# Two-layer graph attention, causal attention and a routed mixture of experts

A Trainium2 kernel in Tile, and a series of changes to it. Each change is traced through the code, then its result is given.

The kernel handles N = 625 tokens as T = 5 tiles of R = 125 rows: two graph-attention layers, a causal attention block, and a layer with E = 8 experts of which each token takes one. Normalized token rows are scattered into `xg` by expert and rank, and the residual sums are scattered into `xr` together with an int32 token index kept in the last column of `xid`. A first step works on 128 rows of expert `first_e` while routing is still being finished, and a `For_i` loop then walks a table of blocks. The matrix engine writes PSUM, the vector and scalar engines evacuate it, and results go to `out` by an indirect scatter that skips indices above N - 1. The framework orders accesses by the bytes they touch, while `add_manual_dep`, `issue_after` and `manual_schedule` add order and `declare_no_dep` removes it.

## The inputs

The reference program's inputs, by name, type and shape:

~~~text
x: float32 [625, 768]
src: int32 [20000]
dst: int32 [20000]
L0_gnn_W1: float32 [768, 1024]
L0_gnn_a_src1: float32 [4, 256]
L0_gnn_a_dst1: float32 [4, 256]
L0_gnn_b1: float32 [1024]
L0_gnn_g1: float32 [1024]
L0_gnn_be1: float32 [1024]
L0_gnn_Wr1: float32 [768, 1024]
L0_gnn_br1: float32 [1024]
L0_gnn_W2: float32 [1024, 768]
L0_gnn_a_src2: float32 [1, 768]
L0_gnn_a_dst2: float32 [1, 768]
L0_gnn_b2: float32 [768]
L0_gnn_g2: float32 [768]
L0_gnn_be2: float32 [768]
L0_gnn_Wr2: float32 [1024, 768]
L0_gnn_br2: float32 [768]
L0_ffn_ln1_g: float32 [768]
L0_ffn_ln1_b: float32 [768]
L0_ffn_ln2_g: float32 [768]
L0_ffn_ln2_b: float32 [768]
L0_ffn_Wq: float32 [12, 768, 64]
L0_ffn_Wk: float32 [12, 768, 64]
L0_ffn_Wv: float32 [12, 768, 64]
L0_ffn_Wp: float32 [768, 768]
L0_ffn_bp: float32 [768]
L0_ffn_Wg: float32 [768, 8]
L0_ffn_W1: float32 [8, 768, 3072]
L0_ffn_b1: float32 [8, 3072]
L0_ffn_W2: float32 [8, 3072, 768]
L0_ffn_b2: float32 [8, 768]
~~~

## The kernel

This version passes the check below. Parts that the changes do not touch are left out, as marked.

~~~python
from contextlib import ExitStack, nullcontext
import concourse.bass as bass
import concourse.tile as tile
from concourse import mybir
from concourse.bass import ds
from concourse.masks import make_identity
from concourse._compat import with_exitstack
F32 = mybir.dt.float32
F16 = mybir.dt.float16
BF16 = mybir.dt.bfloat16
I32 = mybir.dt.int32
U32 = mybir.dt.uint32
AF = mybir.ActivationFunctionType
OP = mybir.AluOpType
AX = mybir.AxisListType
PSUM = bass.MemoryType.PSUM
DRAM = bass.MemoryType.DRAM
N = 625
R = 125
T = N // R
XR = 120
D = 768
KD = D // 128
HC = 1024
KH = HC // 128
HEADS, HID = 4, 256
NE = 20000
EJ = NE // R
GJ = 4
G = EJ // GJ
GE = R * GJ
MAXIN = 126
SH = -(-N // 3)
FIELD = 256.0
SH2 = (N + 1) // 2
FIELD2 = 4096.0
PART = 16
ROUND = 12582912.0
H, HS = 12, 64
E, DF = 8, 3072
B = 128
NS = E + N // B
AHEAD = 24
WARM = 20
FILL = 28
SHUFFLE = (0, 3, 2, 4, 1, 5, 6, 7)
Q = 32
U = B // Q + 1
TA = 3
RE = 640
NR = E * RE + 2 * B
FC = 1024
NFC = DF // FC
NK = DF // 128
BH = E * NK // 2
BLK = FC // 128
NEG = -1.0e30
EPS = 1e-5
ORDER = mybir.DependencyInfo(mybir.DependencyClass.Sync, mybir.DependencyReason.DATA)
# ... lines 60 to 62 left out
def gnn_moe_kernel(ctx: ExitStack, tc: tile.TileContext, p, out):
    nc = tc.nc
    const = ctx.enter_context(tc.tile_pool(name="const", bufs=1))
    keep = ctx.enter_context(tc.tile_pool(name="keep", bufs=1))
    small = ctx.enter_context(tc.tile_pool(name="small", bufs=4))
    dram = ctx.enter_context(tc.tile_pool(name="dram", bufs=1, space=DRAM))
    early = ctx.enter_context(ExitStack())
    wp = early.enter_context(tc.tile_pool(name="wp", bufs=4))
    xg = dram.tile([NR, D], F32, name="xg")
    xr = dram.tile([NR, D + 1], F32, name="xr")
    xid_all = keep.tile([128, T, D + 1], F32, name="xid")
    xid = xid_all[:R]
    x = xid[:, :, :D]
    bT_all = keep.tile([128, E * NK], F32, name="bT_all")
    nc.gpsimd.iota(xid.bitcast(I32)[:, :, D:D + 1].rearrange("p t o -> p (t o)"),
                   pattern=[[R, T]], base=0, channel_multiplier=1)
    def wload(name, k, n, src):
        w = wp.tile([128, 3072], F32, tag="w", name=name)
# ... lines 81 to 90 left out
    ident = const.tile([128, 128], F32, name="ident")
    make_identity(nc, ident)
    eps = const.tile([128, 1], F32, name="eps")
    nc.vector.memset(eps, EPS)
    eps2 = const.tile([128, 1], F32, name="eps2")
    nc.vector.memset(eps2, EPS * EPS)
    nc.scalar.activation(small.tile([R, 1], F32, name="sd"), eps[:R], AF.Sqrt)
    before32 = const.tile([R, R], F32, name="before32")
# ... lines 99 to 101 left out
    before = const.tile([R, R], BF16, name="before")
    nc.vector.tensor_copy(before, before32)
    ones = const.tile([R, R], BF16, name="ones")
    nc.vector.memset(ones, 1.0)
    idr = ident[:R, :R]
    def norm_stats(a, n):
        st = small.tile([R, 2, 6], F32, name="st")
        for i in range(2):
            nc.vector.bn_stats(st[:, i, :], a[:, i * (n // 2):(i + 1) * (n // 2)])
        mv = small.tile([R, 2], F32, name="mv")
        nc.vector.bn_aggr(mv, st.rearrange("p a b -> p (a b)"))
        sd = small.tile([R, 1], F32, name="sd")
        nc.scalar.activation(sd, mv[:, 1:2], AF.Sqrt, bias=eps[:R])
        rs = small.tile([R, 1], F32, name="rstd")
# ... lines 116 to 126 left out
    with tc.tile_pool(name="gnn", bufs=1) as gp:
        C = gp.tile([R, T, N], F32, name="C")
        yT = gp.tile([128, T * D], F32, tag="yT", name="yT")[:, :KD * N]
        yT = yT.rearrange("p (k n) -> p k n", k=KD)
        xl = gp.tile([R, T, HC], F32, tag="xl", name="xl1")
        rows = gp.tile([R, HEADS, N], F32, tag="rows", name="rows1")
        al = gp.tile([R, 2, T, HEADS], F32, tag="al", name="al1")
        def load_bc(tag, v, n, eng=nc.gpsimd):
            b = gp.tile([B, D if tag == "bc4" else HC], F32, tag=tag, name=tag)
            eng.dma_start(b[:, :n], row_bcast(v, n))
            return b[:R, :n]
        def residual(t):
            pr = gp.tile([R, HC], F32, name="pr", bufs=3)
            def half(i, pp):
                for c in range(KD):
                    nc.tensor.matmul(pp[:R, :], yT[:, c, cols(t)], part(wr1, KD, c, i, 512),
                                     start=(c == 0), stop=(c == KD - 1))
                return pr[:, i * 512:(i + 1) * 512]
            return pr, half
        def raised(rows, al, t, h):
            z = gp.tile([R, N], F32, name="z", bufs=4)
            nc.scalar.activation(z, rows[:, h, :], AF.Identity, bias=al[:, 1, t, h:h + 1])
            return z
        def leaky(z):
            nc.vector.scalar_tensor_tensor(z, z, 0.2, z, op0=OP.mult, op1=OP.max)
            return z
        def lifted(rows, al, t, h):
            return leaky(raised(rows, al, t, h))
        with tc.tile_pool(name="oneh", bufs=12) as op_, \
                tc.tile_pool(name="cps", bufs=1, space=PSUM) as cps_, \
                tc.tile_pool(name="pps", bufs=3, space=PSUM) as pps:
            bb = []
            flat = op_.tile([2 * G, GE + MAXIN], F32, name="flat", bufs=1)
# ... lines 160 to 179 left out
            for i in range(2):
                bb.append(op_.tile([BH, 128], F32, name=f"bb{i}", bufs=1))
                nc.sync.dma_start(bb[i], p["L0_ffn_b1"].rearrange("e (k p) -> (e k) p", p=128)
                                  [i * BH:(i + 1) * BH, :])
            def etile(shape, name, dtype=F32):
                return op_.tile([R] + shape, dtype, name=name, bufs=1)
# ... lines 186 to 196 left out
            cps = cps_.tile([R, T, 512], F32, name="cps")
            counting = ExitStack()
            ah = counting.enter_context(tc.tile_pool(name="ahead", bufs=AHEAD))
# ... lines 200 to 206 left out
            def step(n, at, on_act):
                o = ah.tile([R, n], F16, name=f"step{n}", bufs=2 if n > R + SH else None)
# ... lines 209 to 213 left out
            def target(n, at, weight):
                o = ah.tile([R, n], F16, name=f"oh{n}", bufs=2 if n > R else None)
# ... lines 216 to 240 left out
            pt = pps.tile([128, 512], F32, tag="p1", name="pt")
# ... lines 242 to 245 left out
            pt0 = pps.tile([128, 512], F32, tag="p1", name="pt0")
# ... lines 247 to 257 left out
            def deviation(t):
                st = small.tile([R, 2, 6], F32, name="st")
                for i in range(2):
                    nc.vector.bn_stats(st[:, i, :], x[:, t, i * (D // 2):(i + 1) * (D // 2)])
                mv = small.tile([R, 2], F32, name="mv")
                nc.vector.bn_aggr(mv, st.rearrange("p a b -> p (a b)"))
                sd = small.tile([R, 1], F32, name="sd")
                nc.scalar.activation(sd, mv[:, 1:2], AF.Sqrt, bias=eps[:R])
                return mv, sd
            def normalized(t, mv, sd):
                rs = small.tile([R, 1], F32, name="rstd")
                nc.vector.reciprocal(rs, sd)
                y = op_.tile([R, D], F32, name="y", bufs=2)
# ... lines 271 to 277 left out
            tli = op_.tile([1, G], I32, name="tli", bufs=1)
# ... lines 279 to 296 left out
            def overlaps():
# ... lines 298 to 302 left out
                cnti = op_.tile([1, T - 1], I32, name="cnti", bufs=1)
# ... lines 304 to 314 left out
            oki = op_.tile([1, 1], I32, name="oki", bufs=1)
            def examine():
                nc.vector.tensor_copy(flat[:G, GE:], ahead)
                bad = op_.tile([G, 2], F32, name="bad", bufs=1)
                for i, (d, op) in enumerate(((1, OP.is_gt), (MAXIN, OP.is_equal))):
                    m = op_.tile([G, GE], F32, name="wrong", bufs=1)
# ... lines 321 to 323 left out
                one32 = op_.tile([G, 1], F32, name="one32", bufs=1)
                nc.vector.memset(one32, 1.0)
                ptot = pps.tile([128, 512], F32, tag="p1", name="ptot")
# ... lines 327 to 330 left out
            def turn_y(y, t):
# ... lines 332 to 335 left out
                for k in range(0, KD, 3):
                    tp = pps.tile([128, 4, 128], F32, tag="p1", name="tpy")
# ... lines 338 to 341 left out
            def project1(t, i, pp=None, c0=0, c1=KD):
                if pp is None:
                    pp = pps.tile([128, 512], F32, tag="p1", name="pp1")
# ... lines 345 to 350 left out
            def residual1(i):
                pp = pps.tile([128, 512], F32, tag="p1", name="ppr")
                o = res[0][1](i, pp)
                return lambda: nc.scalar.copy(o, pp[:R, :])
            def dots(t):
                for h in range(HEADS):
                    c = slice(h * HID, (h + 1) * HID)
                    for k, b in enumerate((bs, bd)):
                        junk = op_.tile([R, HID], F32, name="junk", bufs=2)
# ... lines 360 to 362 left out
            def spread(t):
                tp = pps.tile([128, 4, 128], F32, tag="p1", name="tpa1")
# ... lines 365 to 370 left out
            def expert_biases():
                tb = pps.tile([128, 512], F32, tag="p1", name="tb")
# ... lines 373 to 377 left out
            def prepare(n):
                for g in [g for _, g in zip(range(n), groups)]:
                    waiting.append((g, [pair(*(a[:, g, j:j + 1] for a in (past, upper, drel)),
                                             j < GJ - 1 or g > 4 and g % 2 == 1)
                                        for j in range(GJ)]))
# ... lines 383 to 453 left out
            ah = counting.enter_context(tc.tile_pool(name="decode", bufs=T))
            def decode(t):
                s = ah.tile([R, SH + 1], F32, name="s")
                nc.scalar.copy(s, cps[:, t, :SH + 1])
                yield
                d = ah.tile([R, SH], F32, name="d")
# ... lines 460 to 473 left out
            def decode2(t):
                d = ah.tile([R, SH2], F32, name="d2", bufs=2)
                nc.scalar.copy(d, cps[:, t, 1:SH2 + 1])
                nc.vector.tensor_tensor(d, cps[:, t, :SH2], d, op=OP.subtract)
                hi = ah.tile([R, SH2], F32, name="hi2", bufs=2)
# ... lines 479 to 504 left out
            nc.scalar.activation(small.tile([R, 1], F32, name="sd"), eps[:R], AF.Exp)
# ... lines 506 to 533 left out
        sx = right.enter_context(tc.tile_pool(name="sx", bufs=1, side="right", reuse_waits="tile"))
        l1g = load_vector(sx.tile([B, D], F32, tag="xa", name="l1g"), p["L0_ffn_ln1_g"])
        l1b = load_vector(sx.tile([B, D + 1], F32, tag="ra", name="l1b")[:, :D], p["L0_ffn_ln1_b"])
        norms = keep.tile([R, T, 4], F32, name="norms")
        with tc.tile_pool(name="gw", bufs=2, reuse_waits="tile") as gw, \
                tc.tile_pool(name="gps", bufs=2, space=PSUM, reuse_waits="tile") as ps, \
                tc.tile_pool(name="hps", bufs=2, space=PSUM, reuse_waits="tile") as hps:
            def psum_half():
                return hps.tile([128, 512], F32, name="ph")
            def turn(dst, src, k, t):
                tp = ps.tile([128, 8, 128], F32, tag="p2", name="tp")
                for i in range(k):
                    nc.tensor.transpose(tp[:, i, :R], src[:, i * 128:(i + 1) * 128], idr)
                nc.scalar.copy(dst[:, :, cols(t)], tp[:, :k, :R])
            class Messages:
                def __init__(self, t, heads):
                    self.t, self.heads = t, heads
                    self.neg = gw.tile([R, N], F32, name="neg", bufs=1)
                    nc.vector.tensor_scalar(self.neg, C[:, t, :], 0.0, NEG, op0=OP.is_equal,
                                            op1=OP.mult)
                    self.tot = small.tile([R, HEADS], F32, name="tot")
                    self.z, self.zT, self.agg = {}, {}, None
                def peak(self, h, z):
                    m = small.tile([R, 2], F32, name="m")
                    nc.vector.tensor_tensor_reduce(z, z, self.neg, scale=1.0, scalar=-3.0e38,
                                                   op0=OP.add, op1=OP.max, accum_out=m[:, 0:1])
                    nc.vector.tensor_scalar_mul(m[:, 1:2], m[:, 0:1], -1.0)
                    nc.scalar.activation(z, z, AF.Exp, bias=m[:, 1:2])
                def mass(self, h, z):
                    self.weighed = nc.vector.scalar_tensor_tensor(
                        z, z, 1.0, C[:, self.t, :], op0=OP.mult, op1=OP.mult,
                        accum_out=self.tot[:, h:h + 1])
                    self.z[h] = z
                def weigh(self, h, rows, al):
                    z = lifted(rows, al, self.t, h)
                    self.peak(h, z)
                    self.mass(h, z)
                def turn(self, h):
                    tp = ps.tile([128, 8, 128], F32, tag="p2", name="tpz")
                    z = self.z.pop(h)
                    for s in range(T):
                        nc.tensor.transpose(tp[:R, s, :R], z[:, cols(s)], idr)
                    self.zT[h] = gw.tile([R, T, R], F32, name="zT")
                    nc.scalar.copy(self.zT[h], tp[:R, :T, :R])
                def gather(self, h, pieces, xl, tag="acc"):
                    if self.agg is None:
                        self.agg = ps.tile([128, 8, 128] if tag == "p2" else [128, 1024], F32,
# ... lines 581 to 588 left out
                def inverse(self):
                    inv = small.tile([R, HEADS], F32, name="inv")
# ... lines 591 to 600 left out
            h1T = gw.tile([128, KH, N], F32, name="h1T", bufs=1)
            msgs = {0: Messages(0, HEADS)}
            for h in range(HEADS + 1):
                if h < HEADS:
                    msgs[0].peak(h, leaky(zs[h]))
                if h:
                    msgs[0].mass(h - 1, zs[h - 1])
            def project_residual(t):
                res[t] = residual(t)
                phs = [psum_half() for i in range(2)]
                for i, ph in enumerate(phs[::-1] if t == 1 else phs):
                    o = res[t][1](i, ph)
                    nc.vector.tensor_add(o, ph[:R, :], br1[:, i * 512:(i + 1) * 512])
            def messages(t, between=None):
                this, then = msgs[t], None
                if t + 1 < T:
                    then = msgs[t + 1] = Messages(t + 1, HEADS)
                for h in range(HEADS):
                    this.turn(h)
                    if then and t == 0 and h == 0:
                        with tc.issue_after(this.weighed.ins):
                            then.weigh(h, rows, al)
                    elif then:
                        then.weigh(h, rows, al)
                    if h:
                        this.gather(h - 1, [((h - 1) * HID, (h - 1) * HID, HID)], xl)
                if between is not None:
                    turn(h1T, between, KH, t - 1)
                h = HEADS - 1
                this.gather(h, [(h * HID, h * HID, HID)], xl)
                inv = this.inverse()
                hw = gw.tile([R, HC], F32, tag="hw", name="hw1")
                for h in range(HEADS):
                    c = slice(h * HID, (h + 1) * HID)
                    nc.vector.scalar_tensor_tensor(hw[:, c], this.agg[:R, c], inv[:, h:h + 1],
                                                   b1[:, c], op0=OP.mult, op1=OP.add)
                norm_affine(hw, hw, HC, g1, be1)
                nc.vector.scalar_tensor_tensor(hw, hw, 0.0, res.pop(t)[0], op0=OP.max, op1=OP.add)
                return hw
            def project(t):
                for i in range(2):
                    ph = psum_half()
                    for c in range(KH):
                        nc.tensor.matmul(ph[:R, :384], h1T[:, c, cols(t)], part(w2, KH, c, i, 384),
                                         start=(c == 0), stop=(c == KH - 1))
                    nc.scalar.copy(xl2[:, t, i * 384:(i + 1) * 384], ph[:R, :384])
                for s, b in enumerate((as2, ad2)):
                    junk = gw.tile([R, HC], F32, tag="hw", name="junk")
                    nc.vector.scalar_tensor_tensor(junk[:, :D], xl2[:, t, :], 1.0, b, op0=OP.mult,
                                                   op1=OP.mult, accum_out=al2[:, s, t, 0:1])
# ... lines 651 to 662 left out
            xl2 = gp.tile([128, T * D], F32, tag="yT", name="xl2")[:R]
            xl2 = xl2.rearrange("p (t d) -> p t d", t=T)
            al2 = gp.tile([R, 2, T, HEADS], F32, name="al2")
# ... lines 666 to 670 left out
            nc.scalar.activation(small.tile([R, 1], F32, name="sd"), eps[:R], AF.Exp)
# ... lines 672 to 686 left out
            rows2 = gp.tile([R, HEADS, N], F32, tag="rows", name="rows2")
            tp = ps.tile([128, 8, 128], F32, tag="p2", name="tpa")
# ... lines 689 to 694 left out
            def finish2(t):
                m = msgs.pop(t)
                inv = m.inverse()
                hw = gw.tile([R, HC], F32, tag="hw", name="hw2")
# ... lines 699 to 726 left out
    pos = [keep.tile([R, 1], I32, name=f"pos{t}") for t in range(T)]
    nblk = keep.tile([1, 1], I32, name="nblk")
    table = keep.tile([1, 2, NS + 1], I32, name="table")
    first = keep.tile([1, 1], I32, name="first")
    sxt = right.enter_context(tc.tile_pool(name="sxt", bufs=1, side="right", reuse_waits="tile"))
    xaT = sxt.tile([128, KD, B], F32, name="xaT")
    pool, SP, PE = mybir.EngineType.Pool, mybir.EngineType.SP, mybir.EngineType.PE
    rt = ctx.enter_context(ExitStack())
    ap = rt.enter_context(tc.tile_pool(name="rt", bufs=1, side="right", reuse_waits="tile"))
    with tc.tile_pool(name="att", bufs=1, reuse_waits="tile") as a1, \
            tc.tile_pool(name="aw", bufs=3, reuse_waits="tile") as aw, \
            tc.tile_pool(name="aps", bufs=2, space=PSUM, reuse_waits="tile") as ps:
        bp, l2g, l2b = (load_vector(ap.tile([B, D], F32, tag=n, name=n), p["L0_ffn_" + m])
                        for n, m in (("bp", "bp"), ("l2g", "ln2_g"), ("l2b", "ln2_b")))
        wg = ap.tile([128, KD, E], F32, name="wg")
        nc.gpsimd.dma_start(wg, p["L0_ffn_Wg"].rearrange("(k p) e -> p k e", p=128))
        zt = ap.tile([B, D + 1], F32, tag="zt", name="zt")
        nc.vector.memset(zt[:, :D], 0.0)
        nc.gpsimd.iota(zt.bitcast(I32)[:, D:D + 1], pattern=[[0, 1]], base=N, channel_multiplier=0)
        def head_weights(name, w, which=(0, 1)):
            got = []
            for i in which:
                t_ = wp.tile([128, 3072], F32, tag="w", name=f"{name}{i}")
# ... lines 750 to 756 left out
        def turn(dst, src, k, t):
            for a in range(0, k, 3):
                tp = ps.tile([128, 512], F32, tag="tp", name="tp")
                for i in range(3):
                    nc.tensor.transpose(tp[:, i * R:(i + 1) * R],
                                        src[:, (a + i) * 128:(a + i + 1) * 128], idr)
                nc.scalar.copy(dst[:, a:a + 3, cols(t)],
                               tp[:, :3 * R].rearrange("p (k t) -> p k t", k=3))
        xx = ap.tile([R, T, D], F32, name="xx")
        hT = ap.tile([128, KD, N], F32, tag="xT", name="hT")
# ... lines 767 to 770 left out
        def first_norm(t):
            st = small.tile([R, 2, 6], F32, name="st1")
# ... lines 773 to 779 left out
            hw = aw.tile([R, D], F32, tag="eT0" if t % 2 else "e", name="h", bufs=1)
# ... lines 781 to 788 left out
        xa = sx.tile([B, D], F32, tag="xa", name="xa")
        ra = sx.tile([B, D + 1], F32, tag="ra", name="ra")
        later = a1.tile([R, N], F32, name="later")
# ... lines 792 to 794 left out
        v = a1.tile([R, T, D], F32, name="v")
        w = head_weights("L0_ffn_Wv", p["L0_ffn_Wv"])
        for t in range(T):
            for i in range(2):
                pp = ps.tile([128, 512], F32, tag="p1", name="pv")
# ... lines 800 to 812 left out
        for i in range(2):
            wpj.append(a1.tile([128, KD, 384], F32, name=f"wpj{i}"))
# ... lines 815 to 817 left out
        for buf, w in ((xg, D), (xr, D + 1)):
            v_ = buf.rearrange("(p b) d -> p b d", b=nb)
            for b in range(0, nb, 8):
                n = min(8, nb - b)
                s = nc.sync.dma_start(v_[:, b:b + n, :], zt[:, None, :w].to_broadcast([B, n, w]))
                tc.add_manual_dep(s.ins, v_done.ins.name, ORDER)
        h2 = ap.tile([R, T, D], F32, tag="xT", name="h2")
        lg = ap.tile([R, T, E], F32, name="lg")
        aT = a1.tile([128, KD, N], F32, tag="aT", name="aT")
        qk = {}
        def queries_keys(j):
            i, c0 = j // 3, (j % 3) * 128
            qk[j] = [aw.tile([128, N], F32, name=n, bufs=2) for n in ("qT", "kT")]
            for dst, w, scale in ((qk[j][0], wq[i], D ** -0.5), (qk[j][1], wk[i], 1.0)):
                for a, b in ((0, SH2), (SH2, N)):
                    pp = ps.tile([128, 512], F32, tag="p1", name="pq")
# ... lines 834 to 848 left out
        def scores(j, part):
            bank = places(part, 512)
            qT, kT = qk[j]
            sc = [ps.tile([128, 1024], F32, tag="sc", name="sc")[:R] for h in range(2)]
# ... lines 853 to 861 left out
        def weigh(j, part, apart=False, sc=None):
            at, bank = places(part), places(part, 512)
            if sc is None:
                sc = scores(j, part)
            e = aw.tile([R, 2, 8 * R], F32, tag="e", name="e", bufs=1)
            of = aw.tile([R, 3, T, 2], F32, name="of")
            nm, den, rd = (of[:, i] for i in range(3))
            def divide(t):
                nc.vector.reciprocal(rd[:, t, :], den[:, t, :])
                for h in range(2):
                    done = nc.vector.tensor_scalar_mul(e[:, h, at[t]], e[:, h, at[t]],
                                                       rd[:, t, h:h + 1])
                return done
            weights[j, part] = e
            for t in part:
                c = at[t]
                for h in range(2):
                    nc.vector.tensor_tensor_reduce(e[:, h, c], sc[h][:, bank[t]],
                                                   later[:, (T - 1 - t) * R:], scale=-1.0,
                                                   scalar=3.0e38, op0=OP.add, op1=OP.min,
                                                   accum_out=nm[:, t, h:h + 1])
                    nc.scalar.activation(e[:, h, c], e[:, h, c], AF.Exp, bias=nm[:, t, h:h + 1],
                                         scale=-1.0, accum_out=den[:, t, h:h + 1])
                if not apart:
                    done = divide(t)
            return divide if apart else done
        def turn_probs(j, part, tag, both=False):
            e, at = weights.pop((j, part)), places(part)
            blocks = [(t, h, u) for t in part for h in range(2) for u in range(t + 1)]
            eT = aw.tile([128, len(blocks), R], F32, tag=f"eT{tag}", name="eT", bufs=1)[:R]
            for k in range(0, len(blocks), 4):
                tp = ps.tile([128, 512], F32, tag="p1" if both and k >= 8 else "tp", name="tpe")
# ... lines 894 to 902 left out
        def mix(j, tiles, tag="p1"):
            for some in tiles:
                o = ps.tile([128, 512], F32, tag=tag, name="o")
                t0 = min(some)
                for t in some:
                    for u in range(t + 1):
                        for h in range(2):
                            c = (2 * j + h) * HS
                            nc.tensor.matmul(o[h * HS:(h + 1) * HS, (t - t0) * R:(t - t0 + 1) * R],
                                             v[:, u, c:c + HS], turned.pop((j, t, h, u)),
                                             start=(u == 0), stop=(u == t))
                (nc.scalar.copy if len(some) > 1 else nc.vector.tensor_copy)(
                    aT[:, j, t0 * R:(t0 + len(some)) * R], o[:, :len(some) * R])
        def tile_turned(src, dst):
            for k in range(0, KD, 3):
                tp = ps.tile([128, 512], F32, tag="tp", name="tp")
# ... lines 919 to 923 left out
        def turn_rows(dst, src, ps, part, copy):
            k0, k1 = ((0, 4), (4, KD))[part]
            tp = ps.tile([128, 512], F32, tag="tp", name="tpx").rearrange("p (k r) -> p k r", k=4)
# ... lines 927 to 934 left out
        def project(t, i, cs, later=None):
            if cs[0] == 0:
                po[t, i] = (ps.tile([128, 1024], F32, tag="sc", name="po")[:, :512] if t == T - 1
                            else ps.tile([128, 512], F32, tag="p1", name="po"))
            for c in cs:
                nc.tensor.matmul(po[t, i][:R, :384], aT[:, c, cols(t)], wpj[i][:, c, :],
                                 start=(c == 0), stop=(c == KD - 1))
            if later is not None:
                later.append((t, i))
            elif cs[-1] == KD - 1:
                collect(t, i)
        def collect(t, i):
            xv = xx[:, t, i * 384:(i + 1) * 384]
            nc.vector.tensor_add(xv, xv, po.pop((t, i))[:R, :384])
            if i == 0:
                stats[t] = small.tile([R, 2, 6], F32, name="st")
            nc.vector.bn_stats(stats[t][:, i, :], xv)
            if i == 1:
                mv = small.tile([R, 2], F32, name="mv")
                nc.vector.bn_aggr(mv, stats[t].rearrange("p a b -> p (a b)"))
                sd = small.tile([R, 1], F32, name="sd")
                nc.scalar.activation(sd, mv[:, 1:2], AF.Sqrt, bias=eps[:R])
                stats[t] = mv, sd
        def second_norm(t):
# ... lines 959 to 963 left out
            rs = small.tile([R, 1], F32, name="rstd")
# ... lines 965 to 967 left out
        def gate_turn(t):
            h2T = ap.tile([B, D + 1], F32, tag="zt", name="h2T")
            h2T = h2T[:, :KD * R].rearrange("p (k t) -> p k t", k=KD)
            h2Ts[t] = tile_turned(h2[:, t, :], h2T)
        def gate(t):
            h2T = h2Ts.pop(t)
            pl = ps.tile([128, 512], F32, tag="tp", name="pl")
            for c in range(KD):
                nc.tensor.matmul(pl[:R, :E], h2T[:, c, :], wg[:, c, :],
                                 start=(c == 0), stop=(c == KD - 1))
            nc.vector.tensor_copy(lg[:, t, :], pl[:R, :E])
            choose(t)
        ef = ap.tile([R, T], F32, name="ef")
        oh = ap.tile([R, T, E], BF16, name="oh")
        io8 = ap.tile([R, E], F32, name="io8")
        nc.gpsimd.iota(io8, pattern=[[1, E]], base=0, channel_multiplier=0,
                       allow_small_or_imprecise_dtypes=True)
        origin = ap.tile([R, 1], F32, name="origin")
        def best(a):
            mx = small.tile([R, 8], F32, name="mx")
            nc.vector.max(mx, a)
            mi = small.tile([R, 8], U32, name="mi")
            nc.vector.max_index(mi, mx, a)
            return mi[:, 0:1]
        def choose(t):
            nc.vector.tensor_copy(ef[:, t:t + 1], best(lg[:, t, :]))
            nc.vector.tensor_scalar(oh[:, t, :], io8, ef[:, t:t + 1], None, op0=OP.is_equal)
        def choose_first():
            pc = ps.tile([128, 512], F32, tag="tp", name="pc")
            nc.tensor.matmul(pc[:R, :E], ones, oh[:, 0, :], start=True, stop=True)
            c0 = small.tile([R, E], F32, name="c0")
            nc.vector.tensor_copy(c0, pc[:R, :E])
            nc.vector.tensor_copy(origin, best(c0))
            nc.vector.tensor_copy(first, origin[0:1, :])
        scatters = {}
        def scatter(buf, src, t):
            s = nc.gpsimd.indirect_dma_start(
                out=buf, out_offset=bass.IndirectOffsetOnAxis(ap=pos[t], axis=0),
                in_=src, in_offset=None)
            for q in scatters.setdefault(id(buf), []):
                tc.declare_no_dep(s.ins, q.ins, reason="other rows")
            scatters[id(buf)].append(s)
        def send(t):
            pk = ps.tile([128, 512], F32, tag="tp", name="pk")
            for s in range(t + 1):
                nc.tensor.matmul(pk[:R, :E], before if s == t else ones, oh[:, s, :],
                                 start=(s == 0), stop=(s == t))
            rank = small.tile([R, E], F32, name="rank")
            slot = small.tile([R, 1], F32, name="slot")
            nc.vector.tensor_tensor_reduce(rank, pk[:R, :E], oh[:, t, :], scale=1.0, scalar=0.0,
                                           op0=OP.mult, op1=OP.add, accum_out=slot)
            nc.vector.tensor_scalar_add(slot, slot, float(Q))
            nc.vector.scalar_tensor_tensor(pos[t], ef[:, t:t + 1], float(RE), slot, op0=OP.mult,
                                           op1=OP.add)
            scatter(xg, h2[:, t, :], t)
        def send_sums(t):
            nc.vector.tensor_add(x[:, t, :], x[:, t, :], xx[:, t, :])
            scatter(xr, xid[:, t, :], t)
        pe_order.enter_context(tc.manual_schedule(engines={PE}))
        for _ in queries_keys(0):
            pass
        last = H // 2 - 1
        wide, rest = (T - 1, 1), (T - 2, 2, 0)
        whole = ((T - 1,), (1, 3, 2, 0))
        for j in range(last):
# ... lines 1033 to 1092 left out
        send(2)
        first_e = nc.values_load(first[0:1, 0:1], engines=[SP, pool], min_val=0, max_val=E - 1)
        nc.gpsimd.dma_start(xa, xg[ds(first_e * RE + Q, B), :])
        for i in range(2):
            project(3, i, (KD - 1,))
# ... lines 1098 to 1102 left out
        for t in range(TA):
            send_sums(t)
        nc.gpsimd.dma_start(ra, xr[ds(first_e * RE + Q, B), :])
# ... lines 1106 to 1110 left out
        for part in range(2):
            turn_rows(xaT, xa, ps, part, (nc.scalar.copy, nc.vector.tensor_copy)[part])
        for t, i in later:
            collect(t, i)
# ... lines 1115 to 1118 left out
    W1, W2, b2 = p["L0_ffn_W1"], p["L0_ffn_W2"], p["L0_ffn_b2"]
    w1, w2 = [None] * NFC, [None] * NFC
    def piece(ew, l, c):
        (w2 if l else w1)[c] = ew.tile([128, FC // 128, D] if l else [128, KD, FC], F32,
                                       name=f"ew{l}_{c}")
    def load_half(to, e, c, k, **cond):
        return nc.sync.dma_start(to, W1[ds(e, 1), :, c * FC:(c + 1) * FC]
                                 .rearrange("o (p k) f -> p (o k) f", p=128)[:, k:k + 3], **cond)
    def load_piece(e, l, c, **cond):
        if l:
            of_e = W2[ds(e, 1), c * FC:(c + 1) * FC, :].rearrange(
                "o (k two p) d -> two p (o k) d", two=2, p=128)
            to = w2[c].rearrange("p (k two) d -> two p k d", two=2)
            return [nc.sync.dma_start(to[i], of_e[i], **cond) for i in range(2)]
        return [load_half(w1[c][:, k:k + 3, :], e, c, k, **cond) for k in range(0, KD, 3)]
    def load_bias(e, **cond):
        nc.sync.dma_start(b2b, b2[ds(e, 1), :].to_broadcast([B, D]), **cond)
    ewa = ctx.enter_context(tc.tile_pool(name="ewa", bufs=1, reuse_waits="tile"))
    mw = ctx.enter_context(tc.tile_pool(name="mw", bufs=2, reuse_waits="tile"))
    sp = ctx.enter_context(tc.tile_pool(name="sps", bufs=2, space=PSUM, reuse_waits="tile"))
    routing = ctx.enter_context(ExitStack())
    ps = routing.enter_context(tc.tile_pool(name="rps", bufs=1, space=PSUM, reuse_waits="tile"))
    piece(ewa, 0, 0)
    piece(ewa, 1, 0)
    load_piece(first_e, 0, 0)
    load_piece(first_e, 1, 0)
    b2b = mw.tile([B, D], F32, name="b2b", bufs=1)
    load_bias(first_e)
    hb = [mw.tile([128, 512], F32, name=f"hb{i}", bufs=1) for i in range(2)]
    hT = [mw.tile([128, 4, 128], F32, name=f"hT{c}", bufs=1) for c in range(2 * NFC)]
    pw = [sp.tile([128, 512], F32, name=f"pw{i}", bufs=1) for i in range(2)]
    rw = mw.tile([B, D + 1], F32, name="rw", bufs=1)
    iw, iq = (mw.tile([B, 1], I32, name=n, bufs=1) for n in ("iw", "iq"))
    def biases(e):
        bT = mw.tile([128, NK], F32, name="bT")
        of_e = bT_all.rearrange("p (e k) -> p e k", k=NK)[:, ds(e, 1), :]
        return bT, nc.vector.tensor_copy(bT, of_e.rearrange("p o k -> p (o k)"))
    def load_first(e, new):
        with tc.manual_schedule(engines={SP}):
            for c in range(NFC):
                load_piece(e, 0, c, cond=new)
    def load_second(e, new):
        with tc.manual_schedule(engines={SP}):
            for c in range(NFC):
                load_piece(e, 1, c, cond=new)
    class Wide:
# ... lines 1165 to 1172 left out
        def into(self, c, copy=nc.vector.tensor_copy):
            M, P, C = self.M, self.P, self.C
            ph = sp.tile([128, 512], F32, name="ph")
            if P == 1:
                w = w1[c // 2].rearrange("p k (j two f) -> p k two j f", two=2, f=128)[:, :, None, c % 2]
            else:
                w = w1[c].rearrange("p k (g j f) -> p k g j f", g=P, f=128)
            for k in range(KD):
                for g in range(P):
                    mm = nc.tensor.matmul(
                        ph[g * M:(g + 1) * M, :C].rearrange("p (j f) -> p j f", f=128),
                        self.xT[:, k, :], w[:, k, g], start=(k == 0), stop=(k == KD - 1))
            self.copied = copy(hb[c % 2][:, :C], ph[:, :C])
            return mm
        def turn(self, c):
            M = self.M
            tp = sp.tile([128, 4, 128], F32, tag="tp", name="tph")
            for k in range(self.K):
                nc.tensor.transpose(tp[:, k, :], hb[c % 2][:, k * 128:(k + 1) * 128], ident)
            for k in range(self.K):
                for g in range(self.P):
                    f = self.block(c, g, k) + (c // 2 if self.P == 1 else c) * BLK
                    r = slice(g * M, (g + 1) * M)
                    self.made = nc.scalar.activation(hT[c][:, k, r], tp[:, k, r], AF.Relu,
                                                     bias=self.bT[:, f:f + 1])
        def out_of(self, c):
            M, P, K, n = self.M, self.P, self.K, self.n
            w = w2[c // 2 if P == 1 else c]
            order = [(k, i) for k in sorted(range(K), key=lambda k: self.block(c, 0, k) % 2)
                     for i in range(2)]
            for k, i in sorted(order, key=lambda o: o[1]) if c == n - 1 else order:
                for g in range(P):
                    mm = nc.tensor.matmul(
                        pw[i][g * M:(g + 1) * M, :384], hT[c][:, k, g * M:(g + 1) * M],
                        w[:, self.block(c, g, k), i * 384:(i + 1) * 384],
                        start=(c == 0 and k == 0), stop=(c == n - 1 and k == K - 1))
            return mm
# ... lines 1210 to 1224 left out
    def prepare(rows, idx, M):
        nc.vector.tensor_copy(idx[:M], rows.bitcast(I32)[:M, D:D + 1])
        nc.vector.tensor_add(rows[:M, :D], rows[:M, :D], b2b[:M])
    def add_up(rows, py, M):
        P = B // M
        yv = rows[:M, :D].rearrange("p (i c) -> p i c", i=2)
        w = 384 * min(P, 4) // 4
        for i in range(2):
            for g in range(P):
                for cc in range(4 // P):
                    cs = slice(cc * w, (cc + 1) * w)
                    nc.vector.tensor_add(yv[:, i, cs], yv[:, i, cs], py[i][g * M:(g + 1) * M, cs])
    def scatter_out(rows, idx, M):
        return nc.gpsimd.indirect_dma_start(
            out=out, out_offset=bass.IndirectOffsetOnAxis(ap=idx[:M], axis=0),
            in_=rows[:M, :D], in_offset=None, bounds_check=N - 1, oob_is_err=False)
    def first_step(xT, bT, rows):
        wide = Wide(B, xT, bT)
        with tc.manual_schedule(engines={PE}):
            wide.into(0)
            begun = wide.into(1)
        yield begun
        with tc.manual_schedule(engines={PE}):
            wide.turn(0)
            wide.turn(1)
            yield wide.out_of(0)
        with tc.manual_schedule(engines={PE}):
            wide.into(2, nc.scalar.copy)
            wide.into(3, nc.scalar.copy)
            wide.turn(2)
            wide.out_of(1)
            for c in range(2, wide.n):
                if c + 2 < wide.n:
                    wide.into(c + 2)
                if c + 1 < wide.n:
                    wide.turn(c + 1)
                wide.out_of(c)
        with tc.issue_after(wide.copied.ins):
            turn_next()
            prepare(rows, iw, B)
        add_up(rows, pw, B)
        scatter_out(rows, iw, B)
        yield wide.made
    first_a = nc.values_load(first[0:1, 0:1], engines=[mybir.EngineType.DVE], min_val=0, max_val=E - 1)
    bT, _ = biases(first_a)
    step_a = first_step(xaT, bT, ra)
    begun = next(step_a)
    with tc.issue_after(begun.ins):
        for t in range(TA, T - 1):
            send(t)
            send_sums(t)
        gate_turn(T - 1)
        gate(T - 1)
    with tc.issue_after(next(step_a).ins):
        send(T - 1)
        send_sums(T - 1)
    pc = ps.tile([128, 512], F32, tag="p1", name="cnt")
    for i, n in ((0, T), (1, TA)):
        for s in range(n):
            nc.tensor.matmul(pc[:1, i * E:(i + 1) * E], ones[:, :1], oh[:, s, :], start=(s == 0),
                             stop=(s == n - 1))
    def row8(name, *shape, tag=None):
        return ap.tile([1, *shape], F32, name=name, tag=tag or name)
    def iota(name, pattern, *shape, base=0):
        a = row8(name, *shape)
        nc.gpsimd.iota(a, pattern=pattern, base=base, channel_multiplier=0,
                       allow_small_or_imprecise_dtypes=True)
        return a
# ... lines 1293 to 1374 left out
    v.scalar_tensor_tensor(at, u, float(Q), from_row, op0=OP.mult, op1=OP.add)
    v.tensor_scalar(tabf[:, 3, :NS], at, float(NR - U * Q), None, op0=OP.min)
    a = tabf[:, 0, :]
    v.scalar_tensor_tensor(a[:, :NS], its_number, 2.0, tabf[:, 1, :NS], op0=OP.mult, op1=OP.add)
    w = tabf[:, 2, :NS]
    v.scalar_tensor_tensor(w, a[:, 1:], 8.0, w, op0=OP.mult, op1=OP.add)
    v.scalar_tensor_tensor(w, a[:, :NS], 128.0, w, op0=OP.mult, op1=OP.add)
    v.tensor_copy(table, tabf[:, 2:, :])
    rt.close()
    ewb = ctx.enter_context(tc.tile_pool(name="ewb", bufs=1, reuse_waits="tile"))
    loads = []
    for l, c in ((0, 1), (1, 1), (0, 2), (1, 2)):
        piece(ewb, l, c)
        loads += load_piece(first_e, l, c)
    first_load = loads[-1]
    def behind(s, first):
        tc.add_manual_dep(s.ins, first.ins.name, ORDER)
    free = xid_all.rearrange("p t d -> p (t d)")
    xb = free[:, :U * Q * KD].rearrange("p (b c) -> p b c", b=U)
    xT = free[:, U * Q * KD:2 * U * Q * KD].rearrange("p (k r) -> p k r", k=KD)
    def unit(w, b):
        return (w if b == 0 else (w + 2) >> 2 if b < 3 else w >> 2) & 1
    def rows_in(row, w=None):
        rows = xg[ds(row, U * Q), :].rearrange("(b r) (q c) -> b q r c", r=Q, q=4)
        for b in range(U):
            cond = {} if w is None else dict(cond=unit(w, b))
            nc.gpsimd.dma_start(xb[:, b, :], rows[b], **cond)
    def turn_next():
        return nc.vector.transpose(xT.rearrange("p j (b r) -> p b j r", r=Q),
                                   xb.rearrange("p b (r j) -> p b j r", r=Q))
    row_0 = nc.values_load(table[0:1, 1, 0:1], engines=[pool], min_val=0, max_val=NR - U * Q)
    rows_in(row_0)
    first_made, = step_a
    right.close()
    routing.close()
    sp2 = ctx.enter_context(tc.tile_pool(name="sp2", bufs=1, space=PSUM, reuse_waits="tile"))
    pq = [sp2.tile([128, 512], F32, name=f"pq{i}") for i in range(2)]
    mq = ctx.enter_context(tc.tile_pool(name="mq", bufs=1, reuse_waits="tile"))
    rq = mq.tile([2 * Q, D + 1], F32, name="rq")
    nc.vector.memset(rq, 0.0)
    idle = mq.tile([1, 8], F32, name="idle")
    rs = mq.tile([2 * Q, 2, 384], F32, name="rs")
    hq = mq.tile([128, NK, Q], F32, name="hq")
    def narrow(bT, *then):
        def into(c):
            ph = sp.tile([128, 4, 128], F32, tag="tp", name="phq").rearrange("p a b -> p (a b)")[:, :BLK * Q]
            w = w1[c].rearrange("p k (j g r) -> p k j g r", g=4, r=Q)
            v = ph.rearrange("p (j r) -> p j r", r=Q)
            for k in range(KD):
                for g in range(4):
                    nc.tensor.matmul(v[g * Q:(g + 1) * Q], xT[:, k, :Q], w[:, k, :, g],
                                     start=(k == 0), stop=(k == KD - 1))
            turned = nc.vector.transpose(hq[:, c * BLK:(c + 1) * BLK], v)
            for j in range(c * BLK, (c + 1) * BLK):
                nc.scalar.activation(hq[:, j, :], hq[:, j, :], AF.Relu, bias=bT[:, j:j + 1])
            return turned
# ... lines 1431 to 1442 left out
        with tc.issue_after(turned.ins):
            prepare(rq, iq, Q)
        yq = rq[:, :D].rearrange("p (i c) -> p i c", i=2)
        for i in range(2):
            nc.vector.tensor_add(rs[:, i, :], yq[:, i, :], pq[i][:2 * Q, :384])
            nc.vector.tensor_add(rs[:, i, :], rs[:, i, :], pq[i][2 * Q:, :384])
            nc.vector.tensor_add(yq[:Q, i, :], rs[:Q, i, :], rs[Q:, i, :])
    def word(i, *engines):
        return nc.values_load(table[0:1, 0, ds(i, 1)], min_val=0, max_val=2047,
                              **(dict(engines=engines) if engines else {}))
    word_0 = word(0, SP)
    load_first((word_0 >> 8) & 7, (word_0 >> 7) & 1)
    n_blk = nc.values_load(nblk[0:1, 0:1], min_val=1, max_val=NS)
    load_bias((word_0 >> 8) & 7, cond=(word_0 >> 7) & 1)
    load_second((word_0 >> 8) & 7, (word_0 >> 7) & 1)
    sp_order.close()
    with tc.For_i(0, n_blk, 1, iteration_sync="reg_based") as i:
        w = word(i)
        then = (w >> 4) & 7, (w >> 3) & 1
        row, row_next = (nc.values_load(table[0:1, 1, ds(k, 1)], engines=[pool], min_val=0,
                                        max_val=NR - U * Q) for k in (i, i + 1))
        nc.gpsimd.dma_start(rq[:Q], xr[ds(row, Q), :], cond=unit(w, 0))
        for b in (1, 3):
            s = nc.gpsimd.dma_start(rw[(b - 1) * Q:(b + 1) * Q], xr[ds(row + b * Q, 2 * Q), :],
                                    cond=unit(w, b))
            behind(s, loads[b - 1])
        rows_in(row_next, word(i + 1, pool))
# ... lines 1470 to 1485 left out
        def scatter_narrow(*others):
            s = scatter_out(rq, iq, Q)
            for o in others:
                tc.declare_no_dep(s.ins, o.ins, reason="other rows")
            behind(s, first_load)
# ... lines 1491 to 1501 left out
        with d64.Else():
            with tc.If((w & 4) == 4) as d128:
                finish(B)
            with d128.Else():
                behind(nc.gpsimd.dma_start(idle, xr[0:1, :8]), loads[4])
                load_second(*then)
                scatter_narrow()
        load_bias(then[0], cond=then[1])
_INS = [
# ... lines 1511 to 1513 left out
    'L0_ffn_ln1_b', 'L0_ffn_ln2_g', 'L0_ffn_ln2_b', 'L0_ffn_Wq', 'L0_ffn_Wk', 'L0_ffn_Wv',
    'L0_ffn_Wp', 'L0_ffn_bp', 'L0_ffn_Wg', 'L0_ffn_W1', 'L0_ffn_b1', 'L0_ffn_W2', 'L0_ffn_b2',
]
def kernel(**inputs):
# ... lines 1518 to 1524 left out
    for name in _INS:
        a = _np.ascontiguousarray(inputs[name])
        arrays[f"in_{name}_dram"] = a
        args[name] = nc.dram_tensor(f"in_{name}_dram", a.shape, _mybir.dt.from_np(a.dtype),
                                    kind="ExternalInput").ap()
    out = nc.dram_tensor("out_0_dram", (N, D), F32, kind="ExternalOutput").ap()
# ... lines 1531 to 1535 left out
~~~

## The check

Each version is built for the chip and then run in the instruction-level simulator with its race detector on. The run must end, and the outputs must be finite and agree with the reference within bounds. A version can fail by a data race (a PSUM bank conflict among them), a semaphore race, a deadlock, NaN or inf, wrong values, a read of memory that it has not written, or a refusal by the build. The simulator fills memory that was never written with NaN and refuses most reads of bytes that still belong to an earlier tile. Tile gives a tile its slot at its first write; tiles of one tag take their slots in the order in which the code first writes them, while other ready work may be reordered; a deadlock over slots is found when the kernel is built.

## Change 1, to the kernel above

~~~diff
--- before.py
+++ after.py
@@ -978,6 +978,7 @@
             nc.vector.tensor_copy(lg[:, t, :], pl[:R, :E])
             choose(t)
         ef = ap.tile([R, T], F32, name="ef")
+        ei = ap.tile([R, T], I32, name="ei")
         oh = ap.tile([R, T, E], BF16, name="oh")
         io8 = ap.tile([R, E], F32, name="io8")
         nc.gpsimd.iota(io8, pattern=[[1, E]], base=0, channel_multiplier=0,
@@ -992,6 +993,7 @@
         def choose(t):
             nc.vector.tensor_copy(ef[:, t:t + 1], best(lg[:, t, :]))
             nc.vector.tensor_scalar(oh[:, t, :], io8, ef[:, t:t + 1], None, op0=OP.is_equal)
+            nc.gpsimd.tensor_copy(ei[:, t:t + 1], ef[:, t:t + 1])
         def choose_first():
             pc = ps.tile([128, 512], F32, tag="tp", name="pc")
             nc.tensor.matmul(pc[:R, :E], ones, oh[:, 0, :], start=True, stop=True)
@@ -1020,6 +1022,11 @@
             nc.vector.scalar_tensor_tensor(pos[t], ef[:, t:t + 1], float(RE), slot, op0=OP.mult,
                                            op1=OP.add)
             scatter(xg, h2[:, t, :], t)
+        def add_sums(t):
+            nc.vector.tensor_add(x[:, t, :], x[:, t, :], xx[:, t, :])
+            nc.gpsimd.indirect_dma_start(
+                out=xx[:, t, :], out_offset=None, in_=p["L0_ffn_b2"],
+                in_offset=bass.IndirectOffsetOnAxis(ap=ei[:, t:t + 1], axis=0))
         def send_sums(t):
             nc.vector.tensor_add(x[:, t, :], x[:, t, :], xx[:, t, :])
             scatter(xr, xid[:, t, :], t)
@@ -1101,8 +1108,7 @@
         mix(last, (latest,), "tp")
         gate_turn(3)
         for t in range(TA):
-            send_sums(t)
-        nc.gpsimd.dma_start(ra, xr[ds(first_e * RE + Q, B), :])
+            add_sums(t)
         project(4, 1, most)
         gate(3)
         later = []
@@ -1116,7 +1122,7 @@
         pe_order.close()
         pe_order.close()
     early.close()
-    W1, W2, b2 = p["L0_ffn_W1"], p["L0_ffn_W2"], p["L0_ffn_b2"]
+    W1, W2 = p["L0_ffn_W1"], p["L0_ffn_W2"]
     w1, w2 = [None] * NFC, [None] * NFC
     def piece(ew, l, c):
         (w2 if l else w1)[c] = ew.tile([128, FC // 128, D] if l else [128, KD, FC], F32,
@@ -1131,8 +1137,6 @@
             to = w2[c].rearrange("p (k two) d -> two p k d", two=2)
             return [nc.sync.dma_start(to[i], of_e[i], **cond) for i in range(2)]
         return [load_half(w1[c][:, k:k + 3, :], e, c, k, **cond) for k in range(0, KD, 3)]
-    def load_bias(e, **cond):
-        nc.sync.dma_start(b2b, b2[ds(e, 1), :].to_broadcast([B, D]), **cond)
     ewa = ctx.enter_context(tc.tile_pool(name="ewa", bufs=1, reuse_waits="tile"))
     mw = ctx.enter_context(tc.tile_pool(name="mw", bufs=2, reuse_waits="tile"))
     sp = ctx.enter_context(tc.tile_pool(name="sps", bufs=2, space=PSUM, reuse_waits="tile"))
@@ -1142,8 +1146,6 @@
     piece(ewa, 1, 0)
     load_piece(first_e, 0, 0)
     load_piece(first_e, 1, 0)
-    b2b = mw.tile([B, D], F32, name="b2b", bufs=1)
-    load_bias(first_e)
     hb = [mw.tile([128, 512], F32, name=f"hb{i}", bufs=1) for i in range(2)]
     hT = [mw.tile([128, 4, 128], F32, name=f"hT{c}", bufs=1) for c in range(2 * NFC)]
     pw = [sp.tile([128, 512], F32, name=f"pw{i}", bufs=1) for i in range(2)]
@@ -1224,7 +1226,6 @@
             return mm
     def prepare(rows, idx, M):
         nc.vector.tensor_copy(idx[:M], rows.bitcast(I32)[:M, D:D + 1])
-        nc.vector.tensor_add(rows[:M, :D], rows[:M, :D], b2b[:M])
     def add_up(rows, py, M):
         P = B // M
         yv = rows[:M, :D].rearrange("p (i c) -> p i c", i=2)
@@ -1272,12 +1273,12 @@
     with tc.issue_after(begun.ins):
         for t in range(TA, T - 1):
             send(t)
-            send_sums(t)
+            add_sums(t)
         gate_turn(T - 1)
         gate(T - 1)
     with tc.issue_after(next(step_a).ins):
         send(T - 1)
-        send_sums(T - 1)
+        add_sums(T - 1)
     pc = ps.tile([128, 512], F32, tag="p1", name="cnt")
     for i, n in ((0, T), (1, TA)):
         for s in range(n):
@@ -1379,7 +1380,7 @@
     w = tabf[:, 2, :NS]
     v.scalar_tensor_tensor(w, a[:, 1:], 8.0, w, op0=OP.mult, op1=OP.add)
     v.scalar_tensor_tensor(w, a[:, :NS], 128.0, w, op0=OP.mult, op1=OP.add)
-    v.tensor_copy(table, tabf[:, 2:, :])
+    tabled = v.tensor_copy(table, tabf[:, 2:, :])
     rt.close()
     ewb = ctx.enter_context(tc.tile_pool(name="ewb", bufs=1, reuse_waits="tile"))
     loads = []
@@ -1404,6 +1405,10 @@
                                    xb.rearrange("p b (r j) -> p b j r", r=Q))
     row_0 = nc.values_load(table[0:1, 1, 0:1], engines=[pool], min_val=0, max_val=NR - U * Q)
     rows_in(row_0)
+    with tc.issue_after(tabled.ins):
+        for t in range(T):
+            send_sums(t)
+    nc.gpsimd.dma_start(ra, xr[ds(first_e * RE + Q, B), :])
     first_made, = step_a
     right.close()
     routing.close()
@@ -1453,7 +1458,6 @@
     word_0 = word(0, SP)
     load_first((word_0 >> 8) & 7, (word_0 >> 7) & 1)
     n_blk = nc.values_load(nblk[0:1, 0:1], min_val=1, max_val=NS)
-    load_bias((word_0 >> 8) & 7, cond=(word_0 >> 7) & 1)
     load_second((word_0 >> 8) & 7, (word_0 >> 7) & 1)
     sp_order.close()
     with tc.For_i(0, n_blk, 1, iteration_sync="reg_based") as i:
@@ -1506,7 +1510,6 @@
                 behind(nc.gpsimd.dma_start(idle, xr[0:1, :8]), loads[4])
                 load_second(*then)
                 scatter_narrow()
-        load_bias(then[0], cond=then[1])
 _INS = [
     'x', 'src', 'dst', 'L0_gnn_W1', 'L0_gnn_a_src1', 'L0_gnn_a_dst1', 'L0_gnn_b1', 'L0_gnn_g1',
     'L0_gnn_be1', 'L0_gnn_Wr1', 'L0_gnn_br1', 'L0_gnn_W2', 'L0_gnn_a_src2', 'L0_gnn_a_dst2',
~~~

The expert output bias is now gathered per token from `L0_ffn_b2` into `xx` and added in `send_sums`, which runs after `rows_in(row_0)`, replacing `b2b`. Two things are to be checked: whether `x` in `xid_all` still holds every token's sums when `send_sums` reads it, and whether `xx` still holds the gathered bias rows when read after `rt.close()`.

`xb = free[:, :U * Q * KD]` is elements 0 to 959 (5 × 32 × 6) of each partition of `xid_all`, where a token tile takes `D + 1` = 769 elements. `rows_in(row_0)` therefore covers `x[:, 0, :]`, the index word at element 768 and `x[:, 1, :191]`. It is written before the loop of `send_sums`, whose adds and scatters touch the same bytes and so follow the load. By then tile 0's sums and its indices 0 to 124 are gone.

`xx` is not the trouble. Its release depends on all its accessors, and the adds after `rt.close()` are among them, so reuse of its bytes waits.

The scatter sends `xid[:, 0, :]` with an `xg` float at element 768. `prepare` copies that word into `idx`, and `scatter_out` skips indices above N - 1 = 624. A normal nonzero float32 read as int32 is at least 8388608 or negative; subnormals aside, only 0.0 gives a valid index, and it names token 0. Tokens 1 to 124 are named by no row, so their rows of `out` stay unwritten and hold the NaN fill.

Verdict: it produces NaN or inf.

Result: the version produced NaN or inf.

~~~text
output 0 (625, 768): relative error nan (under 2e-2 is asked for); farthest at (0, 0): nan for -2.4382429122924805; 96000 of 480000 elements are not finite
~~~

## Change 2, to the kernel above

~~~diff
--- before.py
+++ after.py
@@ -978,6 +978,7 @@
             nc.vector.tensor_copy(lg[:, t, :], pl[:R, :E])
             choose(t)
         ef = ap.tile([R, T], F32, name="ef")
+        ei = ap.tile([R, T], I32, name="ei")
         oh = ap.tile([R, T, E], BF16, name="oh")
         io8 = ap.tile([R, E], F32, name="io8")
         nc.gpsimd.iota(io8, pattern=[[1, E]], base=0, channel_multiplier=0,
@@ -992,6 +993,7 @@
         def choose(t):
             nc.vector.tensor_copy(ef[:, t:t + 1], best(lg[:, t, :]))
             nc.vector.tensor_scalar(oh[:, t, :], io8, ef[:, t:t + 1], None, op0=OP.is_equal)
+            nc.gpsimd.tensor_copy(ei[:, t:t + 1], ef[:, t:t + 1])
         def choose_first():
             pc = ps.tile([128, 512], F32, tag="tp", name="pc")
             nc.tensor.matmul(pc[:R, :E], ones, oh[:, 0, :], start=True, stop=True)
@@ -1020,6 +1022,11 @@
             nc.vector.scalar_tensor_tensor(pos[t], ef[:, t:t + 1], float(RE), slot, op0=OP.mult,
                                            op1=OP.add)
             scatter(xg, h2[:, t, :], t)
+        def add_sums(t):
+            nc.vector.tensor_add(x[:, t, :], x[:, t, :], xx[:, t, :])
+            nc.gpsimd.indirect_dma_start(
+                out=xx[:, t, :], out_offset=None, in_=p["L0_ffn_b2"],
+                in_offset=bass.IndirectOffsetOnAxis(ap=ei[:, t:t + 1], axis=0))
         def send_sums(t):
             nc.vector.tensor_add(x[:, t, :], x[:, t, :], xx[:, t, :])
             scatter(xr, xid[:, t, :], t)
@@ -1101,8 +1108,7 @@
         mix(last, (latest,), "tp")
         gate_turn(3)
         for t in range(TA):
-            send_sums(t)
-        nc.gpsimd.dma_start(ra, xr[ds(first_e * RE + Q, B), :])
+            add_sums(t)
         project(4, 1, most)
         gate(3)
         later = []
@@ -1116,7 +1122,7 @@
         pe_order.close()
         pe_order.close()
     early.close()
-    W1, W2, b2 = p["L0_ffn_W1"], p["L0_ffn_W2"], p["L0_ffn_b2"]
+    W1, W2 = p["L0_ffn_W1"], p["L0_ffn_W2"]
     w1, w2 = [None] * NFC, [None] * NFC
     def piece(ew, l, c):
         (w2 if l else w1)[c] = ew.tile([128, FC // 128, D] if l else [128, KD, FC], F32,
@@ -1131,8 +1137,6 @@
             to = w2[c].rearrange("p (k two) d -> two p k d", two=2)
             return [nc.sync.dma_start(to[i], of_e[i], **cond) for i in range(2)]
         return [load_half(w1[c][:, k:k + 3, :], e, c, k, **cond) for k in range(0, KD, 3)]
-    def load_bias(e, **cond):
-        nc.sync.dma_start(b2b, b2[ds(e, 1), :].to_broadcast([B, D]), **cond)
     ewa = ctx.enter_context(tc.tile_pool(name="ewa", bufs=1, reuse_waits="tile"))
     mw = ctx.enter_context(tc.tile_pool(name="mw", bufs=2, reuse_waits="tile"))
     sp = ctx.enter_context(tc.tile_pool(name="sps", bufs=2, space=PSUM, reuse_waits="tile"))
@@ -1142,8 +1146,6 @@
     piece(ewa, 1, 0)
     load_piece(first_e, 0, 0)
     load_piece(first_e, 1, 0)
-    b2b = mw.tile([B, D], F32, name="b2b", bufs=1)
-    load_bias(first_e)
     hb = [mw.tile([128, 512], F32, name=f"hb{i}", bufs=1) for i in range(2)]
     hT = [mw.tile([128, 4, 128], F32, name=f"hT{c}", bufs=1) for c in range(2 * NFC)]
     pw = [sp.tile([128, 512], F32, name=f"pw{i}", bufs=1) for i in range(2)]
@@ -1224,7 +1226,6 @@
             return mm
     def prepare(rows, idx, M):
         nc.vector.tensor_copy(idx[:M], rows.bitcast(I32)[:M, D:D + 1])
-        nc.vector.tensor_add(rows[:M, :D], rows[:M, :D], b2b[:M])
     def add_up(rows, py, M):
         P = B // M
         yv = rows[:M, :D].rearrange("p (i c) -> p i c", i=2)
@@ -1272,12 +1273,12 @@
     with tc.issue_after(begun.ins):
         for t in range(TA, T - 1):
             send(t)
-            send_sums(t)
+            add_sums(t)
         gate_turn(T - 1)
         gate(T - 1)
     with tc.issue_after(next(step_a).ins):
         send(T - 1)
-        send_sums(T - 1)
+        add_sums(T - 1)
     pc = ps.tile([128, 512], F32, tag="p1", name="cnt")
     for i, n in ((0, T), (1, TA)):
         for s in range(n):
@@ -1379,7 +1380,7 @@
     w = tabf[:, 2, :NS]
     v.scalar_tensor_tensor(w, a[:, 1:], 8.0, w, op0=OP.mult, op1=OP.add)
     v.scalar_tensor_tensor(w, a[:, :NS], 128.0, w, op0=OP.mult, op1=OP.add)
-    v.tensor_copy(table, tabf[:, 2:, :])
+    tabled = v.tensor_copy(table, tabf[:, 2:, :])
     rt.close()
     ewb = ctx.enter_context(tc.tile_pool(name="ewb", bufs=1, reuse_waits="tile"))
     loads = []
@@ -1403,7 +1404,11 @@
         return nc.vector.transpose(xT.rearrange("p j (b r) -> p b j r", r=Q),
                                    xb.rearrange("p b (r j) -> p b j r", r=Q))
     row_0 = nc.values_load(table[0:1, 1, 0:1], engines=[pool], min_val=0, max_val=NR - U * Q)
+    with tc.issue_after(tabled.ins):
+        for t in range(T):
+            send_sums(t)
     rows_in(row_0)
+    nc.gpsimd.dma_start(ra, xr[ds(first_e * RE + Q, B), :])
     first_made, = step_a
     right.close()
     routing.close()
@@ -1453,7 +1458,6 @@
     word_0 = word(0, SP)
     load_first((word_0 >> 8) & 7, (word_0 >> 7) & 1)
     n_blk = nc.values_load(nblk[0:1, 0:1], min_val=1, max_val=NS)
-    load_bias((word_0 >> 8) & 7, cond=(word_0 >> 7) & 1)
     load_second((word_0 >> 8) & 7, (word_0 >> 7) & 1)
     sp_order.close()
     with tc.For_i(0, n_blk, 1, iteration_sync="reg_based") as i:
@@ -1506,7 +1510,6 @@
                 behind(nc.gpsimd.dma_start(idle, xr[0:1, :8]), loads[4])
                 load_second(*then)
                 scatter_narrow()
-        load_bias(then[0], cond=then[1])
 _INS = [
     'x', 'src', 'dst', 'L0_gnn_W1', 'L0_gnn_a_src1', 'L0_gnn_a_dst1', 'L0_gnn_b1', 'L0_gnn_g1',
     'L0_gnn_be1', 'L0_gnn_Wr1', 'L0_gnn_br1', 'L0_gnn_W2', 'L0_gnn_a_src2', 'L0_gnn_a_dst2',
~~~

The output bias is gathered per token into `xx` by `add_sums` and added in `send_sums` before `rows_in(row_0)`, and `b2b` with its loads is removed. Two things are to be checked: whether `xx` keeps the gathered bias rows until `send_sums` reads them after `rt.close()`, and whether `rows_in(row_0)` writes `xb` only after the scatters have read `xid`.

`xx` has its own tag in `ap`, and `add_sums(t)` reads `xx[:, t, :]` before its gather overwrites that slice with the row of `L0_ffn_b2` that `ei` selects. The adds in `send_sums` are its last readers. `rt.close()` and the loads into `ewb` are written before them, but a tile's release depends on all its accessors, so a load that reuses the bytes waits for the adds. The adds wait for `tabled` and the gathers, neither of which needs an `ewb` load, so no circle closes.

`xb` is elements 0 to 959 of each partition of `xid_all`: tile 0, its index at element 768, and the first 191 sums of tile 1. All five `send_sums` calls stand before `rows_in(row_0)`. Its writes overlap what scatters 0 and 1 read, so the tracked dependency makes them wait for those scatters to complete; the shared gpsimd queue alone would not. `turn_next`, writing elements 960 to 1919, comes later still and waits for scatters 1 and 2. Sums, one bias each, and indices reach `xr` intact.

The load of `ra` now also sees tiles 3 and 4, whose rows `xa` was loaded without, so the first step can send wrong rows of those tokens to `out`. The loop still handles these tokens, as in the kernel above, and its scatters to `out` are written later and wait for the first step's.

Verdict: it passes the check.

Result: the version passed the check.

## Change 3, on top of change 2

~~~diff
--- before.py
+++ after.py
@@ -1279,6 +1279,8 @@
     with tc.issue_after(next(step_a).ins):
         send(T - 1)
         add_sums(T - 1)
+        for t in range(TA):
+            send_sums(t)
     pc = ps.tile([128, 512], F32, tag="p1", name="cnt")
     for i, n in ((0, T), (1, TA)):
         for s in range(n):
~~~

A loop calling `send_sums(t)` for the first `TA` tiles is added after `add_sums(T - 1)`, and the later loop over all `T` tiles stays. Two things are to be checked: whether each `x[:, t, :]` scattered last to `xr` contains the gathered bias in `xx` exactly once, and whether scatters to `xr` exempted by `declare_no_dep` write disjoint rows.

`send_sums(t)` is an in-place add, `x[:, t, :]` plus `xx[:, t, :]`, followed by a scatter. In the version it starts from, `add_sums(t)` has already added the residual and refilled `xx[:, t, :]` with the gathered bias, and one call per tile adds that bias. Now tiles 0, 1 and 2 (TA = 3) are called twice. No gather or other printed write touches `xx` between the two calls, so the second add takes the same bias rows again. Those 3 × 125 = 375 tokens hold the sum plus twice `L0_ffn_b2`.

`scatter` exempts every earlier scatter to `xr`, and the two scatters of one tile use the same `pos[t]`, hence the same rows. They stay ordered all the same: the second add overwrites bytes that the first scatter reads, so it waits for that scatter's completion, and the second scatter waits for the add. Scatters of different tiles go to different rows.

The later scatter therefore lands last. The load of `ra` and the loop's loads of `rq` and `rw` follow it and pick up the doubled bias, which is carried into `out`.

Verdict: it gives wrong values.

Result: the version gave wrong values.

~~~text
output 0 (625, 768): relative error 2.955e-02 (under 2e-2 is asked for); farthest at (195, 682): 1.5458261966705322 for 1.1783397197723389
~~~

## Change 4, to the kernel above

~~~diff
--- before.py
+++ after.py
@@ -602,13 +602,13 @@
             msgs = {0: Messages(0, HEADS)}
             for h in range(HEADS + 1):
                 if h < HEADS:
-                    msgs[0].peak(h, leaky(zs[h]))
+                    msgs[0].peak(h, zs[h])
                 if h:
                     msgs[0].mass(h - 1, zs[h - 1])
             def project_residual(t):
                 res[t] = residual(t)
-                phs = [psum_half() for i in range(2)]
-                for i, ph in enumerate(phs[::-1] if t == 1 else phs):
+                for i in range(2):
+                    ph = psum_half()
                     o = res[t][1](i, ph)
                     nc.vector.tensor_add(o, ph[:R, :], br1[:, i * 512:(i + 1) * 512])
             def messages(t, between=None):
@@ -617,10 +617,7 @@
                     then = msgs[t + 1] = Messages(t + 1, HEADS)
                 for h in range(HEADS):
                     this.turn(h)
-                    if then and t == 0 and h == 0:
-                        with tc.issue_after(this.weighed.ins):
-                            then.weigh(h, rows, al)
-                    elif then:
+                    if then:
                         then.weigh(h, rows, al)
                     if h:
                         this.gather(h - 1, [((h - 1) * HID, (h - 1) * HID, HID)], xl)
~~~

The first `Messages` passes `zs[h]` to `peak` without `leaky`, `project_residual` takes its `psum_half` tiles one at a time in fixed order, and the `issue_after` around `then.weigh` is dropped. Two things are to be checked: whether the `z` and `neg` slots are still released before their next first writes, and whether `zs[h]` has already been through the leaky slope when `peak` reads it.

`neg` has one slot, and `Messages(t + 1, HEADS)` first writes it after all four `peak` calls of tile t are written, so those four readers release it. `z` has `bufs=4`; `this.turn(h)` transposes head h before `then.weigh(h, rows, al)` asks for a slot. The dropped `issue_after` was an issue edge, not a data dependency. `psum_half` still has two slots, each freed by its `tensor_add`. The first place holds.

`peak` adds `neg`, takes the maximum and applies `Exp`; it contains no slope. For tiles 1 to 4, `weigh` passes it `lifted`, which is `leaky(raised(...))`. For tile 0, the slope was the in-place `leaky(zs[h])` in the call itself. Had `zs[h]` been sloped before that, the passing kernel would have scaled tile 0's negative scores by 0.04 and the others' by 0.2.

Nothing in the diff puts that call elsewhere. A tile 0 score of -1 now enters the softmax as -1 instead of -0.2, for all four heads. The 125 rows of tile 0 get wrong weights, and `mix`, with `u in range(t + 1)`, carries tile 0 into every later tile.

Verdict: it gives wrong values.

Result: the version gave wrong values.

~~~text
output 0 (625, 768): relative error 2.749e-02 (under 2e-2 is asked for); farthest at (149, 87): 2.1280856132507324 for -0.5601600408554077
~~~

## Change 5, to the kernel above

~~~diff
--- before.py
+++ after.py
@@ -1249,8 +1249,8 @@
             wide.turn(1)
             yield wide.out_of(0)
         with tc.manual_schedule(engines={PE}):
-            wide.into(2, nc.scalar.copy)
-            wide.into(3, nc.scalar.copy)
+            wide.into(2)
+            wide.into(3)
             wide.turn(2)
             wide.out_of(1)
             for c in range(2, wide.n):
@@ -1452,21 +1452,21 @@
                               **(dict(engines=engines) if engines else {}))
     word_0 = word(0, SP)
     load_first((word_0 >> 8) & 7, (word_0 >> 7) & 1)
+    load_second((word_0 >> 8) & 7, (word_0 >> 7) & 1)
+    load_bias((word_0 >> 8) & 7, cond=(word_0 >> 7) & 1)
     n_blk = nc.values_load(nblk[0:1, 0:1], min_val=1, max_val=NS)
-    load_bias((word_0 >> 8) & 7, cond=(word_0 >> 7) & 1)
-    load_second((word_0 >> 8) & 7, (word_0 >> 7) & 1)
     sp_order.close()
     with tc.For_i(0, n_blk, 1, iteration_sync="reg_based") as i:
         w = word(i)
         then = (w >> 4) & 7, (w >> 3) & 1
         row, row_next = (nc.values_load(table[0:1, 1, ds(k, 1)], engines=[pool], min_val=0,
                                         max_val=NR - U * Q) for k in (i, i + 1))
-        nc.gpsimd.dma_start(rq[:Q], xr[ds(row, Q), :], cond=unit(w, 0))
+        rows_in(row_next, word(i + 1, pool))
         for b in (1, 3):
             s = nc.gpsimd.dma_start(rw[(b - 1) * Q:(b + 1) * Q], xr[ds(row + b * Q, 2 * Q), :],
                                     cond=unit(w, b))
             behind(s, loads[b - 1])
-        rows_in(row_next, word(i + 1, pool))
+        nc.gpsimd.dma_start(rq[:Q], xr[ds(row, Q), :], cond=unit(w, 0))
         bT, s = biases((w >> 8) & 7)
         behind(s, first_load)
         of = {M: Wide(M, xT[:, :, Q:Q + M], bT) for M in (64, B)}
~~~

The copies in `wide.into(2)` and `wide.into(3)` move to the vector engine, `load_second` precedes `load_bias`, and the loop issues `rows_in` before the `rw` and `rq` loads. Two things are to be checked: whether each copy into `hb` follows the transposes reading its previous contents, and whether the loads into `xb`, `rw` and `rq` each wait for the last reader of those bytes.

`hb` has two tiles and `into(c)` copies into `hb[c % 2]`. The transposes of `turn(0)` read `hb[0]` and those of `turn(1)` read `hb[1]`; both are written before `wide.into(2)` and `wide.into(3)`. The vector copy of chunk 2 overwrites bytes that `turn(0)` reads, so it waits for those transposes, and chunk 3's waits for `turn(1)`. The dependency follows the bytes, whichever engine copies. Each copy needs matmuls, transposes and weight loads that are all written before it, so the fixed matrix-engine order closes no circle. On the SP queue, `load_second` writes `w2` and `load_bias` writes `b2b`; each waits for its own readers in `first_step`.

In the loop, `rows_in` reads `xg` into `xb`, elements 0 to 959 of `xid_all`; the other loads read `xr` into `rw` and `rq`, separate tiles. None writes a byte that another reads or writes, so their mutual order is free, and each waits for earlier accessors of its own destination, such as `turn_next` for `xb`. Both `behind(s, loads[b - 1])` edges remain. `word(i + 1, pool)` reaches at most column 12 of the table's 13.

Verdict: it passes the check.

Result: the version passed the check.
